# A change to a kernel

A Trainium2 kernel in raw Bass. Each change is traced through the code before it is run; then its result is given, and at the end why.

## The inputs

From the reference program:

~~~python
kernel_name = 'mk_gnn_preln_d2_gnn_r32_1899d2'
~~~

The reference program's inputs, by name, type and shape:

~~~text
x: float32 [3125, 64]
src: int32 [103125]
dst: int32 [103125]
edge_weight: float32 [103125]
L0_gnn_W0: float32 [64, 64]
L0_gnn_b0: float32 [64]
L0_gnn_W1: float32 [64, 64]
L0_gnn_b1: float32 [64]
L1_gnn_W1: float32 [128, 128]
L1_gnn_b1: float32 [128]
L1_gnn_W2: float32 [128, 64]
L1_gnn_b2: float32 [64]
~~~

## The kernel

This version passes the check below. Parts that the changes do not touch are left out, as marked.

~~~python
import math
import concourse.bass as bass
from concourse import mybir
from contextlib import ExitStack
N = 3125
F = 64
HID = 128
E = 103125
PN = 125
NB = N // PN
TE = 128
GT = 17
# ... lines 13 to 18 left out
NS = 128
FIELDS = 5
CB = 7
EB = 26
DB = EB // 2
TURNS = (NG - 1) // 2
CHUNKS = [range(b, min(b + CB, NB)) for b in range(0, NB, CB)]
W = 72
HW = W // 2
HR = 3 * HW
NV = -(-N // W)
NW = N + W
SECOND = 6
EARLY = 8
# ... lines 33 to 40 stand in the diff
WHOLE = 12582912.0
assert OWN >= GE
MIN_NORM = 1e-15
MAXNORM = 1.0 - 0.004
ATANH_MAXNORM = math.atanh(MAXNORM)
ARENA = 30280
ARTANH = [1.0 / k for k in (13, 11, 9, 7, 5, 3)]
SMALL = 0.3
def gnn_kernel(nc, x, src_t, dst_t, w_t, w0T, b0, w1T, b1, W1, eb1, W2, eb2, out):
    f32, bf16, i32 = mybir.dt.float32, mybir.dt.bfloat16, mybir.dt.int32
    ALU = mybir.AluOpType
    ACT = mybir.ActivationFunctionType
    X = mybir.AxisListType.X
    ctx = ExitStack()
    with ctx:
# ... lines 56 to 60 left out
        p_d = nc.dram_tensor("p_table", (N, HID), f32, kind="Internal").ap()
        qf_d = nc.dram_tensor("q_full", (N, HID), f32, kind="Internal").ap()
        slot_d = nc.dram_tensor("slot_rows", (NG + AHEAD, 2 * EB * NS), bf16, kind="Internal").ap()
        a_d = nc.dram_tensor("adjacency", (NG, 128, NB * W), f32, kind="Internal").ap()
        q_d = nc.dram_tensor("q_table", (NW, 3 * HID), bf16, kind="Internal").ap()
# ... lines 66 to 68 left out
        x_sb = sb("x_sb", [PN, NB, F])
        A = sb("A", [PN, NB, F])
# ... lines 71 to 73 left out
        B = Bw[0:PN, :].rearrange("p (b f) -> p b f", b=NB)
        C = Cw[0:PN, :].rearrange("p (b f) -> p b f", b=NB)
        HT = HTw[0:F + 1, 0:NB * PN].rearrange("f (b p) -> f b p", b=NB)
        aggTw = sb("aggTw", [128, NW])
        RT = sb("RT", [HID, NW])
# ... lines 79 to 81 left out
        W1a = sb("W1a", [F, HID])
        W1b = sb("W1b", [F + 1, HID])
        W1ab = sb("W1ab", [F + 1, HID])
        W2_sb = sb("W2_sb", [HID, F])
        yb = sb("yb", [128, 2, F])
        ZQ = sb("ZQ", [W, 3 * HID], bf16)
# ... lines 88 to 93 left out
        before = sb("before", [128, 128], bf16)
        rampi = sb("rampi", [128, 128], i32)
        ramp = sb("ramp", [128, 128])
        rampb = sb("rampb", [128, 128], bf16)
        ramp1b = sb("ramp1b", [128, W], bf16)
# ... lines 99 to 118 left out
        arena = sb("arena", [128, ARENA])
        at = [0]
        def carve(words, dt=f32, parts=128):
            at[0] += words
            assert at[0] <= ARENA, at[0]
            view = arena[0:parts, at[0] - words:at[0]]
            return view if dt == f32 else view.bitcast(dt)
        BK = [carve(GT * DB, bf16).rearrange("p (t b) -> p t b", b=EB) for _ in range(2)]
        S1 = [carve(GTP * NS // 2, bf16).rearrange("p (s t) -> p s t", t=GTP) for _ in range(2)]
        GF = [carve(GT * FIELDS * DB, bf16).rearrange("p (t f b) -> p t f b", f=FIELDS, b=EB)
              for _ in range(2)]
        OS = [carve(NB * 64, bf16).rearrange("p (b n) -> p b n", b=NB) for _ in range(2)]
        OD = carve(NB * HW, bf16).rearrange("p (b w) -> p b w", w=W)
        WD = [carve(3 * NB * HW, bf16).rearrange("p (c b w) -> p c b w", c=3, w=W) for _ in range(2)]
        AB = [carve(NB * W).rearrange("p (b w) -> p b w", w=W) for _ in range(2)]
        kept = at[0] - 2 * NB * W
        starts = list(range(0, kept - NB * W + 1, NB * W)) + list(range(at[0], ARENA - NB * W + 1, NB * W))
        assert len(starts) >= SECOND + EARLY
        ABS = [arena[:, i:i + NB * W].rearrange("p (b w) -> p b w", w=W) for i in starts[0:SECOND + EARLY]]
        OC = [Cw[:, i * GT * HW:(i + 1) * GT * HW].bitcast(bf16).rearrange("p (t w) -> p t w", w=W) for i in range(2)]
        offb = [Cw[:, 2 * GT * HW + i * GT:2 * GT * HW + (i + 1) * GT].bitcast(bf16).rearrange("p (t d) -> p t d", d=2)
                for i in range(2)]
        fieldT = carve(TILES * FIELDS, bf16).rearrange("p (t f d) -> p t f d", f=FIELDS, d=2)
        bktT = carve(TILES, bf16).rearrange("p (t d) -> p t d", d=2)
        rankT = carve((NG + AHEAD) * GTP // 2, bf16)
        slot_of = carve(NS * GTP // 2, bf16).rearrange("p (s t) -> p s t", t=GTP)
        minus = carve(64, bf16)[0:1, :]
        third = [carve(NB) for _ in range(2)]
        at[0] = 0
        PQ = carve(NB * HID)[0:PN].rearrange("p (b h) -> p b h", h=HID)
# ... lines 149 to 167 stand in the diff
            OT0,
            (HTw[0:HR, 0:NB * NS // 2], HTw[0:HR, NB * NS // 2:NB * NS]))]
        src_bc, dst_bc = Bw[:, :].bitcast(bf16), Cw[0:112, :].bitcast(bf16)
        at[0] = early
# ... lines 172 to 178 stand in the diff
        srcI = arena[:, TILES:2 * TILES].bitcast(i32)
        u = [arena[:, i * TILES:(i + 1) * TILES] for i in range(2, 6)]
        ui = arena[:, 6 * TILES:7 * TILES].bitcast(i32)
        PS = ctx.enter_context(nc.psum_tensor("PS", [128, 4096], f32))
        MU = PS[0:PN, 0:NB * F].rearrange("p (b f) -> p b f", b=NB)
        def bank(n):
            return PS[:, 512 * n:512 * n + 512]
        prefix_ps = bank(0)[:, 0:GT * EB].rearrange("p (t b) -> p t b", b=EB)
        slots_ps = bank(1)[:, 0:FIELDS * EB].rearrange("p (f b) -> p f b", b=EB)
        agg_ps = bank(2)[:, 0:W]
        row_t_ps = bank(3)[0:2 * EB, 0:NS]
        agg2_ps = [bank(4 + k)[:, 0:W] for k in range(2)]
        cnt_ps = [bank(2 + k)[:, 0:W] for k in range(2)]
        blocks_ps = [bank(4 + c)[:, 0:len(bs) * W].rearrange("p (b w) -> p b w", w=W)
                     for c, bs in enumerate(CHUNKS)]
        any_ps = bank(6)[:, 0:W]
        rs_ps = bank(7)[:, 0:W]
        pq_ps = [bank(c)[0:PN, :].rearrange("p (b h) -> p b h", h=HID)[:, 0:len(bs), :] for c, bs in enumerate(QUADS)]
        ts_ps = [bank(q).rearrange("p (b h) -> p b h", h=HID)[:, 0:len(bs), :] for q, bs in enumerate(QUADS)]
# ... lines 198 to 200 left out
        sums_ps = [PS[0:PN, o:o + NB * F].rearrange("p (b f) -> p b f", b=NB) for o in (2048, 2048 - F)]
# ... lines 202 to 221 left out
        p_stored, q3_set, q_stored = sem("p_stored"), sem("q3_set"), sem("q_stored")
# ... lines 223 to 229 left out
        def counts(name, n=1):
            made = [sem(f"{name}{i}") for i in range(n)]
            loop_sems.extend(made)
            return made if n > 1 else made[0]
        def nth(i):
            return i + 1 + PRIMED
        primed = sem("primed")
        bucket_set, field_set, prefix_done, rank_set, slot1_set, slots_done, slots_set = (
            counts(n) for n in ("bucket_set", "field_set", "prefix_done", "rank_set", "slot1_set", "slots_done",
                                "slots_set"))
        dst1_set, onehots_set, third_set = counts("dst1_set"), counts("onehots_set"), counts("third_set")
        blocks_done, blocks_set = (counts(n, len(CHUNKS)) for n in ("blocks_done", "blocks_set"))
        applied, added = counts("applied"), counts("added")
        saved = counts("saved")
        a_stored = sem("a_stored")
        a_in = [sem(f"a_in{k}") for k in range(SECOND + EARLY)]
        applied2, added2, counted, cdloc_set, cone_set = (counts(n) for n in (
            "applied2", "added2", "counted", "cdloc_set", "cone_set"))
        rt_added = counts("rt_added")
        bc_in = sem("bc_in")
# ... lines 250 to 256 stand in the diff
            "any_idx", "any_gathered", "any_gathered_q"))
        any_rows, any_dloc, any_onehot, any_sum, any_added, any_qidx = (
            [counts(f"{n}{i}_") for i in range(3)] for n in (
                "any_rows", "any_dloc", "any_onehot", "any_sum", "any_added", "any_qidx"))
        qf_stored, any_cleared = sem("qf_stored"), sem("any_cleared")
        block = ctx.enter_context(nc.Block())
        def groups(eng, body):
            body(0, 0, 0)
            with eng.Fori(0, PAIRS) as j:
                body(2 * j + 1, 1, j)
                body(2 * j + 2, 0, j + 1)
            if NG % 2 == 0:
                body(NG - 1, 1, PAIRS)
        def turns(eng, body):
            body(0, 0)
            body(1, 1)
            with eng.Fori(1, TURNS) as j:
                body(2 * j, 0)
# ... lines 275 to 283 stand in the diff
            return isinstance(g, int) and g == NG - 1
        def from_third(g):
            return not (isinstance(g, int) and g < 2)
        def second_groups(eng, body):
            for g in range(SECOND):
                body(g, g, 0, g % 2)
            rounds = LOOPED // SECOND
            with eng.Fori(1, rounds) as j:
                for r in range(SECOND):
                    body(SECOND * j + r, r, j, r % 2)
            for g in range(rounds * SECOND, LOOPED):
                body(g, g % SECOND, g // SECOND, g % 2)
            for g in range(LOOPED, NG - 2):
# ... lines 297 to 305 left out
        def _(sp):
            def by_sixteens(dest, source):
                return [(dest[ps], source[ps]) for ps in (slice(0, 112), slice(112, PN))]
# ... lines 309 to 388 left out
            with sp.If(fast == 0):
# ... lines 390 to 393 left out
                sp.dma_start(qf_d.rearrange("(p b) f -> p b f", b=NB), QF).then_inc(qf_stored, 16)
# ... lines 395 to 397 left out
            def load_q(dest, base, done):
                for part in range(3):
                    sp.dma_start(dest[HW * part:HW * part + HW, :, :],
                                 q_d[bass.ds(base, W), HID * part:HID * part + HID]
# ... lines 402 to 411 left out
            with sp.If(fast == 1):
                for c, bs in enumerate(QUADS):
                    sp.wait_ge(q3_set, c + 1)
                    b = slice(bs[0], bs[-1] + 1)
                    for d, s in by_sixteens(q_d[0:N, :].rearrange("(p b) f -> p b f", b=NB)[:, b, :]
                                            .rearrange("p b f -> p (b f)"),
                                            Q3[:, b, :, :].rearrange("p b c h -> p (b c h)")):
                        sp.dma_start(d, s).then_inc(q_stored, 16)
                sp.wait_ge(q_stored, 32 * len(QUADS))
# ... lines 421 to 423 left out
            for n, b in ((2, slice(0, 16)), (len(EIGHTS), slice(16, NB))):
# ... lines 425 to 430 left out
        def _(pool):
# ... lines 432 to 435 left out
            pool.iota(vtabi[:, :], [[W, NV]], base=0, channel_multiplier=0).then_inc(consts_set, 1)
# ... lines 437 to 460 left out
            pool.tensor_scalar(u[1], u[1], WHOLE, None, ALU.subtract).then_inc(src_step, 1)
# ... lines 462 to 464 left out
            pool.tensor_tensor(u[0], u[0], u[2], ALU.subtract).then_inc(src_set, 1)
# ... lines 466 to 487 left out
                                .then_inc(any_gathered_q[i], 16)
            fast = in_order(pool, 1)
            for l in range(2):
                if l == 1:
                    with pool.If(fast == 1):
                        pool.wait_ge(folded_ps, len(FOLDS))
                        pool.wait_ge(rows_ps, 1)
                        pool.memset(degree, 0.0).then_inc(agg_cleared, 1)
                        pool.memset(aggTw[:, :], 0.0).then_inc(agg_cleared, 1)
                with pool.If(fast == 0):
                    pool.wait_ge(xt_stored, 16 * (l + 1))
                    any_gather(l, xt_d, G)
            with pool.If(fast == 0):
# ... lines 501 to 515 stand in the diff
        def _(sc):
            done = {"asked": 0, "answers": 0, "squares": 0}
            def answer(fn):
                done["asked"] += 1
                done["answers"] += 1
                sc.wait_ge(asked, done["asked"])
                nc.scalar.activation(ans[0:PN, :], arg[0:PN, :], fn).then_inc(answered, 1)
            def answer_tanh():
                answer(ACT.Sqrt)
                sc.wait_ge(answered, done["answers"])
                done["answers"] += 1
                nc.scalar.activation(arg[0:PN, :], ans[0:PN, :], ACT.Tanh).then_inc(answered, 1)
            def square(dst, source):
                done["squares"] += 1
                sc.wait_ge(square_asked, done["squares"])
                nc.scalar.activation(dst, source, ACT.Square).then_inc(square_set, 1)
            def copy_ht(e):
                for c, bs in enumerate(QUADS):
                    sc.wait_ge(ht_ps, len(QUADS) * e + c + 1)
                    ps = bank(c)[0:F, 0:PN * len(bs)].rearrange("f (b p) -> f b p", p=PN)
                    nc.scalar.activation(HT[0:F, bs[0]:bs[-1] + 1, :], ps, ACT.Copy).then_inc(ht_quad, 1)
            def take_slots(g, k):
                sc.wait_ge(slots_done, nth(g))
                sc.wait_ge(onehots_set, nth(g - 2))
                nc.scalar.activation(slot_dst[:, bass.ds(g, 1), :, :].rearrange("p g b d -> p (g b) d"),
                                     slots_ps[:, 1, 0:NB].unsqueeze(2).broadcast_to([128, NB, 2]), ACT.Copy)
                nc.scalar.activation(third[k], slots_ps[:, 4, 0:NB], ACT.Copy)
                nc.scalar.activation(slots[k][:, :, :, :].rearrange("p f b d -> p (f b) d"),
                                     slots_ps.rearrange("p f b -> p (f b)").unsqueeze(2)
                                     .broadcast_to([128, FIELDS * EB, 2]), ACT.Copy).then_inc(slots_set, 1)
            def third_weights(g, k):
# ... lines 547 to 549 left out
                for bs in CHUNKS[1:]:
                    for b in bs:
                        last = nc.scalar.activation(WD[k][:, 2, b, :], OD[:, b, :], ACT.Copy, scale=third[k][:, b:b + 1])
                    last.then_inc(third_set, 1)
            def take_rows(g, k):
                sc.wait_ge(row_done, nth(g))
                sc.wait_ge(row_saved, nth(g - 2))
                nc.scalar.activation(slot_row[k][:, :], row_t_ps, ACT.Copy).then_inc(row_set, 1)
            def evict(g, k, n):
# ... lines 559 to 563 left out
                for c, bs in enumerate(CHUNKS):
                    sc.wait_ge(blocks_done[c], nth(g))
                    nc.scalar.activation(AB[k][:, bs[0]:bs[-1] + 1, :], blocks_ps[c], ACT.Copy)\
                        .then_inc(blocks_set[c], 1)
            def twice(table):
                return table.unsqueeze(2).broadcast_to([128, TILES, 2])
            sc.wait_ge(src_in, 16)
            nc.scalar.activation(u[0], srcI, ACT.Copy).then_inc(src_cast, 1)
            sc.wait_ge(dst_in, 16)
            nc.scalar.activation(dstT[:, :], dstI, ACT.Copy).then_inc(dst_set, 1)
            sc.wait_ge(w_in, 16)
            nc.scalar.activation(fieldT[:, :, 2, :], twice(wT[:, :]), ACT.Copy).then_inc(w_first, 1)
# ... lines 576 to 584 left out
            nc.scalar.activation(fieldT[:, :, 3, :], twice(u[3]), ACT.Copy).then_inc(w_second, 1)
            sc.wait_ge(src_set, 1)
            nc.scalar.activation(fieldT[:, :, 0, :], twice(u[1]), ACT.Copy).then_inc(fields_set, 1)
            sc.wait_ge(off_set, 1)
            nc.scalar.activation(fieldT[:, :, 1, :], twice(offT[:, :]), ACT.Copy, bias=1.0).then_inc(fields_set, 1)
            answer(ACT.Sqrt)
            answer_tanh()
            for l in range(2):
# ... lines 593 to 606 left out
                if l == 0:
                    for i, (c, n) in enumerate(FOLDS):
                        sc.wait_ge(folded_ps, i + 1)
                        nc.scalar.activation(HT[0:F, :, c // NB:(c + n) // NB],
                                             fold_ps[i][:, 0:n].rearrange("f (p b) -> f b p", b=NB),
                                             ACT.Relu).then_inc(ht_set, 1)
                square(B[:, :, :], sums_ps[l])
                if l == 1:
                    nc.scalar.activation(C[:, :, :], sums_ps[l], ACT.Relu).then_inc(relu_squared, 1)
# ... lines 616 to 624 left out
            with sc.If(fast == 0):
                for c in range(len(QUADS)):
                    sc.wait_ge(q_ps, c + 1)
                    nc.scalar.activation(quad(QF, c), pq_ps[c], ACT.Copy).then_inc(q_set, 1)
                    sc.wait_ge(q_set, c + 1)
                    sc.sem_inc(q_read, 1)
                for c in range(len(QUADS)):
                    sc.wait_ge(p_ps, c + 1)
                    nc.scalar.activation(quad(PQ, c), pq_ps[c], ACT.Copy).then_inc(p_set, 1)
                    sc.wait_ge(p_set, c + 1)
                    sc.sem_inc(p_rest, 1)
            with sc.If(fast == 1):
                for c in range(len(QUADS) + 1):
                    if c < len(QUADS):
                        sc.wait_ge(q_ps, c + 1)
                        nc.scalar.activation(quad(Q3, c)[:, :, 0, :], pq_ps[c], ACT.Copy).then_inc(q_first, 1)
                    if c:
                        sc.wait_ge(q_read, c)
                        nc.scalar.activation(quad(Q3, c - 1)[:, :, 1, :], quad(RQ, c - 1), ACT.Copy)\
                            .then_inc(q_second, 1)
                for c in range(len(QUADS) + 1):
                    if c < len(QUADS):
                        sc.wait_ge(p_ps, c + 1)
                        nc.scalar.activation(quad(P3, c)[:, :, 0, :], pq_ps[c], ACT.Copy).then_inc(p_first, 1)
                    if c:
                        sc.wait_ge(p_rest, c)
                        nc.scalar.activation(quad(P3, c - 1)[:, :, 1, :], quad(RP, c - 1), ACT.Copy)\
                            .then_inc(p_second, 1)
            for c, bs in enumerate(QUADS):
                sc.wait_ge(self_ps, c + 1)
                nc.scalar.activation(RT[:, 0:N].rearrange("f (p b) -> f b p", b=NB)[:, bs[0]:bs[-1] + 1, :],
# ... lines 656 to 672 stand in the diff
                turns(sc, relu)
        @block.vector
        def _(ve):
            n_vec = [0]
            n_ask, n_answer = [0], [0]
            n_square = [0]
            def link(ins):
                n_vec[0] += 1
                ins.then_inc(vec, 1)
                ve.wait_ge(vec, n_vec[0])
            def post(expr):
                n_ask[0] += 1
                expr.then_inc(asked, 1)
# ... lines 686 to 696 left out
            P_ = slice(0, PN)
# ... lines 698 to 703 left out
            def each(i):
                return row(i).unsqueeze(1).broadcast_to([PN, 2, NB])
# ... lines 706 to 719 left out
            def wide(r, b=slice(0, NB)):
                return r[:, b].unsqueeze(2).broadcast_to([PN, b.stop - b.start, F])
            def layer_norm(dst, source):
                for b in PIECES:
                    link(ve.tensor_reduce(row(T1)[:, b], source[:, b, :], X, ALU.add))
                for b in PIECES:
                    link(ve.scalar_tensor_tensor(dst[:, b, :], wide(row(T1), b), -1.0 / F, source[:, b, :],
                                                 ALU.mult, ALU.add))
                    ask_square()
                for i, b in enumerate(PIECES):
# ... lines 730 to 733 left out
                for b in PIECES:
                    link(ve.scalar_tensor_tensor(dst[:, b, :], dst[:, b, :], 0.0, wide(row(T1), b), ALU.max, ALU.mult))
                    ve.sem_inc(norm_in, 1)
            def linear(l):
                y = yb[P_, l, :].unsqueeze(1).broadcast_to([PN, NB, F])
# ... lines 739 to 795 left out
            ve.tensor_copy(ramp[:, :], rampi[:, :])
            link(ve.tensor_copy(rampb[:, :], rampi[:, :]))
            ve.tensor_copy(ramp1b[:, :], ramp[:, 1:1 + W])
            ve.tensor_copy(slot_of, rampb[:, 0:NS].unsqueeze(2).broadcast_to([128, NS, GTP]))
            ve.tensor_copy(colp[:, :], colpi[:, :])
            link(ve.tensor_copy(vtab[:, :], vtabi[:, :]))
            for a in range(2):
                ts(halfp[:, 2 + a:3 + a], colp[:, :], float((a + 1) * HW), ALU.is_ge, -float(HW), ALU.mult)
            tt(halfp[:, 2:3], halfp[:, 2:3], halfp[:, 3:4], ALU.add)
            tt(halfp[:, 0:1], halfp[:, 2:3], colp[:, :], ALU.add)
            ts(halfp[:, 1:2], halfp[:, 0:1], float(HW), ALU.add)
# ... lines 807 to 810 left out
            def twice(table):
                return table.unsqueeze(2).broadcast_to([128, TILES, 2])
# ... lines 813 to 816 left out
            ve.tensor_tensor(u[3], wT[:, :], fieldT[:, :, 2, 0], ALU.subtract).then_inc(rest_set, 1)
# ... lines 818 to 822 left out
            ve.tensor_tensor(offT[:, :].rearrange("p (g t) -> p g t", t=GT),
                             dstT[:, :].rearrange("p (g t) -> p g t", t=GT),
                             basef[:, :].unsqueeze(2).broadcast_to([128, NG + AHEAD, GT]), ALU.subtract)\
                .then_inc(off_set, 1)
            ve.wait_ge(off_set, 1)
            ts(u[2], offT[:, :], float(W), ALU.is_lt)
# ... lines 829 to 834 left out
            tt(fieldT[:, :, 4, :], twice(u[3]), fieldT[:, :, 3, :], ALU.subtract)
            ve.wait_ge(base_ps, 2)
            link(ve.tensor_scalar(flag[:, 1:2], PS[:, 3072:3073], float(E), None, ALU.is_equal))
# ... lines 838 to 846 left out
            tt(yb[P_, :, :], yb[P_, :, :], rows[P_, T, 0:2].unsqueeze(2).broadcast_to([PN, 2, F]), ALU.mult)
# ... lines 848 to 851 left out
            def pairs(ap, n):
                return ap.rearrange("p (n d) -> p n d", d=2).unsqueeze(1).broadcast_to([128, n, ap.shape[1] // 2, 2])
            def bucket_edges(g, k):
                ve.wait_ge(prefix_done, nth(g - 2))
                ve.wait_ge(field_set, nth(g - 2))
                nc.vector.tensor_tensor(BK[k].rearrange("p t (b d) -> p t b d", d=2), pairs(rampb[:, 0:EB], GT),
                                        bktT[:, bass.ds(g * GT, GT), :].unsqueeze(2).broadcast_to([128, GT, DB, 2]),
                                        ALU.is_equal).then_inc(bucket_set, 1)
            def edge_fields(g, k):
# ... lines 861 to 863 left out
                nc.vector.tensor_tensor(GF[k].rearrange("p t f (b d) -> p t f b d", d=2),
                                        BK[k].rearrange("p t (b d) -> p t b d", d=2).unsqueeze(2).broadcast_to(shape),
                                        fieldT[:, bass.ds(g * GT, GT), :, :].unsqueeze(3).broadcast_to(shape),
# ... lines 867 to 871 left out
            def rank_onehots(g, k):
                ve.wait_ge(slots_done, nth(g - 2))
                ve.wait_ge(rank_set, nth(g))
                nc.vector.tensor_tensor(S1[k], slot_of,
                                        rankT[:, bass.ds(g * GTP, GTP)].unsqueeze(1).broadcast_to([128, NS, GTP]),
                                        ALU.is_equal).then_inc(slot1_set, 1)
            def slot_destinations(g, k):
                ve.wait_ge(slots_set, nth(g))
                ve.wait_ge(third_set, nth(3 * g - 1))
                nc.vector.tensor_tensor(OD.rearrange("p b (w d) -> p b w d", d=2), pairs(ramp1b[:, :], NB),
                                        slots[k][:, 1, 0:NB, :].unsqueeze(2).broadcast_to([128, NB, HW, 2]),
                                        ALU.is_equal).then_inc(dst1_set, 1)
            def slot_sources(g, k):
                ve.wait_ge(blocks_done[-1], nth(g - 2))
                nc.vector.tensor_tensor(OS[k].rearrange("p b (n d) -> p b n d", d=2), pairs(rampb[:, :], NB),
                                        slots[k][:, 0, 0:NB, :].unsqueeze(2).broadcast_to([128, NB, 64, 2]),
                                        ALU.is_equal)
            def slot_weights(g, k):
                ve.wait_ge(dst1_set, nth(g))
                for c, n in ((2, CB), (0, NB), (1, NB)):
                    last = nc.vector.tensor_tensor(
                        WD[k][:, c, 0:n].rearrange("p b (w d) -> p b w d", d=2),
                        OD[:, 0:n].rearrange("p b (w d) -> p b w d", d=2),
                        slots[k][:, 2 + c, 0:n, :].unsqueeze(2).broadcast_to([128, n, HW, 2]), ALU.mult)
                last.then_inc(onehots_set, 1)
            def add_sums(g):
# ... lines 898 to 900 left out
                win = aggTw[:, bass.ds(base, W)]
# ... lines 902 to 936 left out
            def second_layer():
                def count_onehots(g, k):
                    ve.wait_ge(counted, nth(g - 2))
                    nc.vector.tensor_copy(offb[k], offT[:, bass.ds(g * GT, GT)].unsqueeze(2)
                                          .broadcast_to([128, GT, 2])).then_inc(cdloc_set, 1)
                    ve.wait_ge(cdloc_set, nth(g))
                    shape = [128, GT, HW, 2]
                    nc.vector.tensor_tensor(OC[k].rearrange("p t (w d) -> p t w d", d=2),
                                            rampb[:, 0:W].rearrange("p (w d) -> p w d", d=2).unsqueeze(1)
                                            .broadcast_to(shape),
                                            offb[k].unsqueeze(2).broadcast_to(shape),
                                            ALU.is_equal).then_inc(cone_set, 1)
                def body(g, at_k, n, k):
# ... lines 950 to 954 left out
                    win = aggTw[:, bass.ds(base, W)]
                    nc.vector.tensor_tensor(win, win, agg2_ps[k], ALU.add).then_inc(added2, 1)
                    ve.wait_ge(counted, nth(g))
                    win = degree[:, bass.ds(base, W)]
# ... lines 959 to 962 left out
            def any_order(i):
# ... lines 964 to 974 left out
                with ve.Fori(0, NG) as g:
# ... lines 976 to 983 left out
                    if i == 2:
                        nc.vector.tensor_tensor(GP[0], GP[0], GP[1], ALU.add).then_inc(any_dloc[i], 1)
                        ve.wait_ge(any_dloc[i], (NV + 1) * g + 1 + PRIMED)
                        nc.vector.tensor_scalar(H0, GP[0], 0.0, None, ALU.max).then_inc(any_rows[i], 1)
                    else:
                        nc.vector.tensor_tensor(M[:, :, 0:F], G, wT[:, cols].unsqueeze(2)
                                                .broadcast_to([128, GT, F]), ALU.mult).then_inc(any_rows[i], 1)
                    with ve.Fori(0, NV) as v:
                        n = g * NV + v
                        ve.wait_ge(any_onehot[i], nth(n - 1))
                        nc.vector.tensor_scalar(dloc[0][:, :], dstT[:, cols], vtab[:, bass.ds(v, 1)], None,
                                                ALU.subtract).then_inc(any_dloc[i], 1)
                        ve.wait_ge(any_dloc[i], nth(n + (g + 1 if i == 2 else 0)))
                        ve.wait_ge(any_sum[i], nth(n - 1))
                        for t in range(GT):
                            last = nc.vector.tensor_scalar(O0[:, t, :], ramp[:, 0:W], dloc[0][:, t:t + 1],
                                                           None, ALU.is_equal)
# ... lines 1001 to 1003 left out
                        if i < 2:
                            win = degree[0:1, bass.ds(v * W, W)]
                            nc.vector.tensor_tensor(win, win, any_ps[F:F + 1, :], ALU.add)
                        win = dest[:, bass.ds(v * W, W)]
                        nc.vector.tensor_tensor(win, win, source, ALU.add).then_inc(any_added[i], 1)
                ve.wait_ge(any_added[i], nth(NG * NV - 1))
            def answer_ranks():
                ve.wait_ge(ranks_ps, 1)
                link(ve.tensor_scalar(flag[:, 4:5], ranks_flag_ps, 128.0, None, ALU.is_equal))
# ... lines 1013 to 1058 left out
            link(ve.tensor_copy(row(Z), PS[0:PN, 3584:3584 + NB]))
            ts(row(Z), row(Z), 1.0, ALU.add, 1.0, ALU.max)
            link(ve.reciprocal(row(Z), row(Z)))
            tt(x_sb[:, :, :], x_sb[:, :, :], b2b[P_, :].unsqueeze(1).broadcast_to([PN, NB, F]), ALU.add)
            link(ve.memset(RT[:, N:NW], 0.0))
            def quad(table, c):
                return table[:, QUADS[c][0]:QUADS[c][-1] + 1]
            def source_onehots(g, k):
                ve.wait_ge(bc_in, 32 * (g + 1))
                if from_third(g):
                    ve.wait_ge(s_t_done, nth(len(QUADS) * (g - 1) - 1))
                nc.vector.tensor_scalar(OTs[k].rearrange("p b s -> p (b s)"), src_bc[0:PN, :], colp[0:PN, :], None,
                                        ALU.is_equal).then_inc(s_source_set, 1)
            def destination_onehots(k, a):
                return nc.vector.tensor_scalar(OTd[k][a].rearrange("p b s -> p (b s)"), dst_bc[0:HR, :],
                                               halfp[0:HR, 2 + a:3 + a], None, ALU.is_equal)
# ... lines 1075 to 1092 stand in the diff
                    last = destination_onehots(0, a)
                last.then_inc(s_spread_set, 1)
                for c in range(len(QUADS) + 1):
                    if c < len(QUADS):
                        ve.wait_ge(q_first, c + 1)
                        ve.tensor_tensor(quad(RQ, c), pq_ps[c], quad(Q3, c)[:, :, 0, :], ALU.subtract)\
                            .then_inc(q_read, 1)
                    if c:
                        ve.wait_ge(q_second, c)
                        ve.tensor_tensor(quad(Q3, c - 1)[:, :, 2, :], quad(RQ, c - 1), quad(Q3, c - 1)[:, :, 1, :],
                                         ALU.subtract).then_inc(q3_set, 1)
                for c in range(len(QUADS) + 1):
                    if c < len(QUADS):
                        ve.wait_ge(p_first, c + 1)
                        ve.tensor_tensor(quad(RP, c), pq_ps[c], quad(P3, c)[:, :, 0, :], ALU.subtract)\
                            .then_inc(p_rest, 1)
                    if c:
                        ve.wait_ge(p_second, c)
                        ve.tensor_tensor(quad(P3, c - 1)[:, :, 2, :], quad(RP, c - 1), quad(P3, c - 1)[:, :, 1, :],
                                         ALU.subtract).then_inc(p3_set, 1)
                ve.wait_ge(p3_set, len(QUADS))
                ve.wait_ge(q3_set, len(QUADS))
            with ve.If(fast == 0):
                ve.wait_ge(self_set, len(QUADS))
            def add_messages(g):
                base = window(ve, g)
                ve.wait_ge(s_sum_done, nth(g))
                ve.wait_ge(rt_added, nth(g - 1))
                win = RT[:, bass.ds(base, W)]
                nc.vector.tensor_tensor(win, win, rs_ps, ALU.add).then_inc(rt_added, 1)
            def add_step(g, k):
                ahead = not is_last(g)
                if from_third(g):
# ... lines 1126 to 1132 stand in the diff
                    if ahead and q == 1:
# ... lines 1134 to 1142 stand in the diff
                add_messages(NG - 2)
                add_messages(NG - 1)
                ve.wait_ge(rt_added, nth(NG - 1))
            with ve.If(fast == 0):
                any_order(2)
            ve.sem_inc(fin_ps, 1)
            for c, bs in enumerate(EIGHTS):
                b = slice(bs[0], bs[-1] + 1)
                ve.wait_ge(fin_ps, c + 2)
                tt(A[:, b, :], MU[:, b, :], wide(row(Z))[:, b, :], ALU.mult)
                ve.tensor_tensor(A[:, b, :], A[:, b, :], x_sb[:, b, :], ALU.add).then_inc(fin_set, 1)
        @block.tensor
        def _(pe):
            mm = nc.tensor.matmul
            node_halves = (slice(0, F), slice(F, PN))
            halves = (slice(0, F), slice(F, HID))
            def transposes(e):
                for c, bs in enumerate(QUADS):
                    if bs[0] in (p.start for p in PIECES):
                        pe.wait_ge(norm_in, len(PIECES) * e + (1 if bs[0] == 0 else 2))
                    for i, b in enumerate(bs):
                        last = nc.tensor.transpose(bank(c)[0:F, PN * i:PN * i + PN], A[:, b, :], ident[0:PN, 0:PN])
                    last.then_inc(ht_ps, 1)
            def product(weights, by_quad):
                for c, bs in enumerate(QUADS):
                    if by_quad:
                        pe.wait_ge(ht_quad, c + 1)
                    for b in bs:
                        for ps in node_halves:
                            last = mm(MU[ps, b, :], HT[0:F, b, ps], weights, start=True, stop=True)
# ... lines 1173 to 1175 left out
            mm(PS[:, 3584:3584 + NG + AHEAD], ones[0:1, :], dstT[0:1, :].rearrange("p (g t) -> p g t", t=GT)[:, :, 0],
# ... lines 1177 to 1181 left out
            mm(PS[:, 3072:3073], ones[:, :], flag[:, 0:1], start=True, stop=True).then_inc(base_ps, 1)
            pe.wait_ge(primed, 1)
            def prefix(g, k):
                pe.wait_ge(bucket_set, nth(g))
                pe.wait_ge(rank_set, nth(g - 1))
                mm(prefix_ps, before[:, :], BK[k], start=True, stop=False)
                mm(prefix_ps, minus, onesb[0:1, 0:EB].unsqueeze(1).broadcast_to([1, GT, EB]), start=False, stop=False)
                for d in range(1, GT):
                    last = mm(prefix_ps[:, d:GT, :], onesb[:, :], BK[k][:, 0:GT - d, :], start=False,
                              stop=(d == GT - 1))
                last.then_inc(prefix_done, 1)
            def fill_slots(g, k):
# ... lines 1194 to 1196 left out
                for t in range(GT):
                    last = mm(slots_ps, S1[k][:, :, t], GF[k][:, t, :, :], start=(t == 0), stop=(t == GT - 1))
                last.then_inc(slots_done, 1)
            def blocks(g, k):
                pe.wait_ge(onehots_set, nth(g))
                for c, bs in enumerate(CHUNKS):
# ... lines 1203 to 1205 left out
                    for i, b in enumerate(bs):
                        for part in range(3):
                            last = mm(blocks_ps[c][:, i, :], OS[k][:, b, :], WD[k][:, part, b, :],
                                      start=(part == 0), stop=(part == 2))
                    last.then_inc(blocks_done[c], 1)
            def slot_rows(g, k):
                pe.wait_ge(slots_set, nth(g))
                pe.wait_ge(row_set, nth(g - 1))
                mm(row_t_ps, slots[k][:, 0:2, :, 0].rearrange("p f b -> p (f b)"), identb[:, :], start=True, stop=True)\
                    .then_inc(row_done, 1)
            def apply(done, sums, adjacency, pieces=False):
                for b in range(NB):
                    if pieces and b in (p.start for p in PIECES):
                        pe.wait_ge(xt_set, len(PIECES) + (1 if b == 0 else 2))
                    half = slice(F * (b % 2), F * (b % 2) + F)
                    last = mm(sums[half, :], A[:, b, :], adjacency[0:PN, b, :], start=(b < 2), stop=(b >= NB - 2))
# ... lines 1222 to 1226 left out
            def sum_flags():
                pe.wait_ge(ranks_set, 1)
                mm(ranks_flag_ps, ones[:, :], flag[:, 3:4], start=True, stop=True).then_inc(ranks_ps, 1)
# ... lines 1230 to 1236 left out
            def second_body(g, at_k, n, k):
# ... lines 1238 to 1245 left out
                for t in range(GT):
                    quarter = slice(32 * (t % 4), 32 * (t % 4) + 32)
                    last = mm(cnt_ps[k][quarter, :], onesb[:, 0:32], OC[k][:, t, :], start=(t < 4), stop=(t >= GT - 4))
                last.then_inc(counted, 1)
            def any_order(i):
                with pe.Fori(0, NG) as g:
                    with pe.Fori(0, NV) as v:
# ... lines 1253 to 1256 left out
                        for t in range(GT):
                            last = mm(any_ps if i == 2 else any_ps[0:F + 1, :],
                                      H0[:, t, :] if i == 2 else M[:, t, :], O0[:, t, :],
                                      start=(t == 0), stop=(t == GT - 1))
                        last.then_inc(any_sum[i], 1)
            for l in range(2):
# ... lines 1263 to 1284 left out
                if l == 0:
                    for i, (c, n) in enumerate(FOLDS):
                        mm(fold_ps[i][:, 0:n], ident2[:, :], aggTw[:, c:c + n], start=True, stop=True)\
                            .then_inc(folded_ps, 1)
                    pe.wait_ge(ht_set, 3)
                for b in range(NB):
                    for ps in node_halves:
                        last = mm(sums_ps[l][ps, b, :], blocks[:, b, ps], ident2[:, :], start=True, stop=True)
# ... lines 1293 to 1296 left out
            for b in range(NB):
                for ps in node_halves:
                    last = mm(PS[ps, 3584 + b:3585 + b], degree[:, 0:N].rearrange("f (p b) -> f b p", b=NB)[:, b, ps],
# ... lines 1300 to 1302 left out
            for c, bs in enumerate(QUADS):
                pe.wait_ge(ht_quad, len(QUADS) + c + 1)
                for i, b in enumerate(bs):
                    for ps in node_halves:
                        last = mm(pq_ps[c][ps, i, :], HT[:, b, ps], W1b[:, :], start=True, stop=True)
                last.then_inc(q_ps, 1)
            for c, bs in enumerate(QUADS):
                pe.wait_ge(q_read, c + 1)
                for i, b in enumerate(bs):
                    for ps in node_halves:
                        last = mm(pq_ps[c][ps, i, :], HT[0:F, b, ps], W1a[:, :], start=True, stop=True)
                last.then_inc(p_ps, 1)
            for c, bs in enumerate(QUADS):
                pe.wait_ge(p_rest, c + 1)
                o = bank(c)[:, 0:PN * len(bs)]
                for half in halves:
                    last = mm(o[half, :], W1ab[:, half], HT[:, bs[0]:bs[-1] + 1, :].rearrange("f b p -> f (b p)"),
                              start=True, stop=True)
                last.then_inc(self_ps, 1)
            def spread(g, k):
                pe.wait_ge(s_spread_set, nth(g))
                pe.wait_ge(qs_in[k], 24 * (g - k) + 48)
                for q, bs in enumerate(QUADS):
                    if not from_second(g):
# ... lines 1327 to 1334 stand in the diff
                            mm(ps, OTs[k][:, b, :], P3[:, b, part, :], start=(part == 0), stop=False)
                        for a in range(2):
                            last = mm(ps, OTd[k][a][:, b, :], qs[k][:, a, :], start=False, stop=(a == 1))
                    last.then_inc(s_t_done, 1)
            def sum_messages(g, k):
                if not (isinstance(g, int) and g == 0):
# ... lines 1341 to 1358 stand in the diff
                    spread(g + 1, 1 - k)
                sum_messages(g, k)
            with pe.If(fast == 1):
                pe.wait_ge(p3_set, len(QUADS))
                spread(0, 0)
                turns(pe, sum_step)
            with pe.If(fast == 0):
                pe.wait_ge(self_set, len(QUADS))
                any_order(2)
            pe.wait_ge(fin_ps, 1)
            for bs in EIGHTS:
                for b in bs:
                    for ps in node_halves:
                        last = mm(MU[ps, b, :], RT[:, 0:N].rearrange("f (p b) -> f b p", b=NB)[:, b, ps], W2_sb[:, :],
                                  start=True, stop=True)
                last.then_inc(fin_ps, 1)
def kernel(**inputs):
# ... lines 1376 to 1381 left out
    given = [
        ("x", inputs["x"]), ("src", tiles(inputs["src"], np.arange(TILES * TE - E) % N)), ("dst", tiles(inputs["dst"], -1)),
# ... lines 1384 to 1399 left out
~~~

## The check

Each version is built for the chip and then run in the instruction-level simulator with its race detector on. The run must end, and the outputs must be finite and agree with the reference within bounds. A version can fail by a data race, a semaphore race, a deadlock, NaN or inf, wrong values, a read of memory that it has not written, or a refusal by the build. The simulator fills memory that was never written with NaN and refuses most reads of bytes that still belong to an earlier tile.

## Change 1, to the kernel above

~~~diff
--- before.py
+++ after.py
@@ -33,8 +33,7 @@
 LOOPED = NG - EARLY - 2
 PRIMED = 2
 QUADS = [range(b, min(b + 4, NB)) for b in range(0, NB, 4)]
-SPLIT = (0, 1, 2, 3, 4)
-NSPLIT = 4 * len(SPLIT)
+LOWS = len(QUADS) - 1
 PIECES = [slice(0, 16), slice(16, NB)]
 EIGHTS = [range(b, min(b + 8, NB)) for b in range(0, NB, 8)]
 OWN = 4096.0
@@ -149,19 +148,21 @@
         P3 = carve(NB * 3 * HID // 2, bf16, PN).rearrange("p (b c h) -> p b c h", c=3, h=HID)
         GP = [carve(GT * HID).rearrange("p (t h) -> p t h", h=HID) for _ in range(2)]
         early = at[0]
+        FREE = 2 * GT * HID - 27 * HID
         Hs = [arena[:, 0:NB * HID].rearrange("p (b h) -> p b h", h=HID),
-              carve(NB * HID).rearrange("p (b h) -> p b h", h=HID)]
-        H0 = Hs[1][:, 0:GT, :]
+              arena[:, early - FREE:early - FREE + NB * HID].rearrange("p (b h) -> p b h", h=HID)]
+        H0 = carve(NB * HID).rearrange("p (b h) -> p b h", h=HID)[:, 0:GT, :]
         O0 = carve(GT * W).rearrange("p (t w) -> p t w", w=W)
         at[0] += NB * 3 * HID // 2 - NB * HID - GT * W
         qs = [arena[0:HR, early - GT * HID * 2 + (25 + i) * HID:early - GT * HID * 2 + (26 + i) * HID].bitcast(bf16)
               .rearrange("p (a h) -> p a h", h=HID) for i in range(2)]
         OTs = [carve(NB * NS // 2, bf16, PN).rearrange("p (b s) -> p b s", s=NS) for _ in range(2)]
-        Os = [carve((NB - NSPLIT) * W).rearrange("p (b w) -> p b w", w=W) for _ in range(2)]
-        OB = [carve(NSPLIT * HW, bf16).rearrange("p (b w) -> p b w", w=W) for _ in range(2)]
+        OB = [arena[:, early - FREE + NB * HID + i * NB * HW:early - FREE + NB * HID + (i + 1) * NB * HW].bitcast(bf16)
+              .rearrange("p (b w) -> p b w", w=W) for i in range(2)]
         end = at[0]
-        RQ = arena[0:PN, end:end + NB * HID].rearrange("p (b h) -> p b h", h=HID)
-        H3 = [carve(NSPLIT * 3 * HID // 2, bf16).rearrange("p (b c h) -> p b c h", c=3, h=HID) for _ in range(2)]
+        RQ, RP = (arena[0:PN, end + i * NB * HID:end + (i + 1) * NB * HID].rearrange("p (b h) -> p b h", h=HID)
+                  for i in range(2))
+        H3 = [carve(NB * 3 * HID // 2, bf16).rearrange("p (b c h) -> p b c h", c=3, h=HID) for _ in range(2)]
         OT0 = [arena[0:HR, early - GT * HID * 2 + i * NB * NS // 2:early - GT * HID * 2 + (i + 1) * NB * NS // 2]
                for i in range(2)]
         OTd = [[v.bitcast(bf16).rearrange("p (b s) -> p b s", s=NS) for v in pair] for pair in (
@@ -172,7 +173,6 @@
         Q3 = carve(NB * 3 * HID // 2, bf16, PN).rearrange("p (b c h) -> p b c h", c=3, h=HID)
         at[0] = end - NB * HID
         QF = carve(NB * HID, parts=PN).rearrange("p (b h) -> p b h", h=HID)
-        RP = QF
         G = GP[0][:, 0:GTP // 2, :].rearrange("p t (a f) -> p (t a) f", a=2)[:, 0:GT, :]
         M = H0.rearrange("p t h -> p (t h)")[:, 0:GT * (F + 1)].rearrange("p (t f) -> p t f", t=GT)
         dstI = arena[:, 0:TILES].bitcast(i32)
@@ -250,7 +250,8 @@
         qs_in = [sem(f"qs_in{k}") for k in range(2)]
         s_source_set, s_spread_set, s_onehot_set, s_t_done, s_relu_set, s_sum_done = (counts(n) for n in (
             "s_source_set", "s_spread_set", "s_onehot_set", "s_t_done", "s_relu_set", "s_sum_done"))
-        s_rest_set, s_mid_set, s_low_set = (counts(n) for n in ("s_rest_set", "s_mid_set", "s_low_set"))
+        s_rest_set, s_mid_set, s_low_set, s_last_set = (counts(n) for n in (
+            "s_rest_set", "s_mid_set", "s_low_set", "s_last_set"))
         row_done, row_set, row_saved = (counts(n) for n in ("row_done", "row_set", "row_saved"))
         row_stored, p3_set = sem("row_stored"), sem("p3_set")
         any_idx, any_gathered, any_gathered_q = ([sem(f"{n}{i}") for i in range(3)] for n in (
@@ -275,9 +276,8 @@
                 body(2 * j + 1, 1)
             for g in range(2 * TURNS, NG):
                 body(g, g % 2)
-        def split_slot(q):
-            i = SPLIT.index(q)
-            return i, slice(4 * i, 4 * i + 4)
+        def quad_at(q):
+            return slice(QUADS[q][0], QUADS[q][-1] + 1)
         def from_second(g):
             return not (isinstance(g, int) and g == 0)
         def is_last(g):
@@ -501,15 +501,12 @@
                 pool.wait_ge(p_stored, 32)
                 pool.wait_ge(qf_stored, 16)
                 any_gather(2, p_d, GP[0])
-            def low(g, k, q):
-                i, at_b = split_slot(q)
-                pool.wait_ge(s_mid_set, nth(len(SPLIT) * g + i))
-                nc.gpsimd.tensor_tensor(H3[k][:, at_b, 2, :], Hs[k][:, 4 * q:4 * q + 4, :], H3[k][:, at_b, 1, :],
-                                        ALU.subtract).then_inc(s_low_set, 1)
             def low_parts(g, k):
                 pool.wait_ge(s_sum_done, nth(g - 2))
-                for q in SPLIT:
-                    low(g, k, q)
+                for q in range(LOWS):
+                    pool.wait_ge(s_mid_set, nth(len(QUADS) * g + q))
+                    nc.gpsimd.tensor_tensor(H3[k][:, quad_at(q), 2, :], Hs[k][:, quad_at(q), :],
+                                            H3[k][:, quad_at(q), 1, :], ALU.subtract).then_inc(s_low_set, 1)
             with pool.If(fast == 1):
                 turns(pool, low_parts)
         @block.scalar
@@ -656,17 +653,17 @@
                                      bank(c)[:, 0:PN * len(bs)].rearrange("f (b p) -> f b p", p=PN),
                                      ACT.Relu).then_inc(self_set, 1)
             def middle(g, k, q):
-                i, at_b = split_slot(q)
-                sc.wait_ge(s_rest_set, nth(len(SPLIT) * g + i))
-                nc.scalar.activation(H3[k][:, at_b, 1, :], Hs[k][:, 4 * q:4 * q + 4, :], ACT.Copy).then_inc(s_mid_set, 1)
+                sc.wait_ge(s_rest_set, nth(len(QUADS) * g + q))
+                nc.scalar.activation(H3[k][:, quad_at(q), 1, :], Hs[k][:, quad_at(q), :], ACT.Copy)\
+                    .then_inc(s_mid_set, 1)
             def relu(g, k):
                 sc.wait_ge(s_sum_done, nth(g - 2))
-                for q, bs in enumerate(QUADS):
+                for q in range(len(QUADS)):
                     sc.wait_ge(s_t_done, nth(len(QUADS) * g + q))
-                    whole = H3[k][:, split_slot(q)[1], 0, :] if q in SPLIT else Hs[k][:, bs[0]:bs[-1] + 1, :]
-                    nc.scalar.activation(whole, ts_ps[q], ACT.Relu).then_inc(s_relu_set, 1)
-                    if q - 1 in SPLIT:
+                    nc.scalar.activation(H3[k][:, quad_at(q), 0, :], ts_ps[q], ACT.Relu).then_inc(s_relu_set, 1)
+                    if q:
                         middle(g, k, q - 1)
+                middle(g, k, len(QUADS) - 1)
             with sc.If(fast == 1):
                 sc.wait_ge(q_stored, 32 * len(QUADS))
                 sc.wait_ge(p3_set, len(QUADS))
@@ -1075,18 +1072,19 @@
             def sum_onehots(g, k):
                 ve.wait_ge(s_sum_done, nth(g - 2))
                 dst = slot_dst[:, bass.ds(g, 1), :, :].rearrange("p g b d -> p (g b) d")
-                pair, plain = [128, NSPLIT, HW, 2], [128, NB - NSPLIT, W]
+                pair = [128, NB, HW, 2]
                 nc.vector.tensor_tensor(OB[k].rearrange("p b (w d) -> p b w d", d=2),
                                         ramp1b[:, :].rearrange("p (w d) -> p w d", d=2).unsqueeze(1).broadcast_to(pair),
-                                        dst[:, 0:NSPLIT, :].unsqueeze(2).broadcast_to(pair), ALU.is_equal)
-                nc.vector.tensor_tensor(Os[k], ramp[:, 1:1 + W].unsqueeze(1).broadcast_to(plain),
-                                        dst[:, NSPLIT:NB, 0].unsqueeze(2).broadcast_to(plain),
-                                        ALU.is_equal).then_inc(s_onehot_set, 1)
+                                        dst.unsqueeze(2).broadcast_to(pair), ALU.is_equal).then_inc(s_onehot_set, 1)
             def rest(g, k, q):
-                i, at_b = split_slot(q)
                 ve.wait_ge(s_relu_set, nth(len(QUADS) * g + q))
-                nc.vector.scalar_tensor_tensor(Hs[k][:, 4 * q:4 * q + 4, :], ts_ps[q], 0.0, H3[k][:, at_b, 0, :],
+                nc.vector.scalar_tensor_tensor(Hs[k][:, quad_at(q), :], ts_ps[q], 0.0, H3[k][:, quad_at(q), 0, :],
                                                ALU.max, ALU.subtract).then_inc(s_rest_set, 1)
+            def last_low(g, k):
+                q = LOWS
+                ve.wait_ge(s_mid_set, nth(len(QUADS) * g + q))
+                nc.vector.tensor_tensor(H3[k][:, quad_at(q), 2, :], Hs[k][:, quad_at(q), :], H3[k][:, quad_at(q), 1, :],
+                                        ALU.subtract).then_inc(s_last_set, 1)
             with ve.If(fast == 1):
                 source_onehots(0, 0)
                 for a in range(2):
@@ -1126,7 +1124,7 @@
                     add_messages(g - 2)
                 if ahead:
                     source_onehots(g + 1, 1 - k)
-                for q in SPLIT:
+                for q in range(len(QUADS)):
                     rest(g, k, q)
                     if ahead and q < 2:
                         last = destination_onehots(1 - k, q)
@@ -1134,9 +1132,11 @@
                         last.then_inc(s_spread_set, 1)
                 if ahead:
                     sum_onehots(g + 1, 1 - k)
+                last_low(g, k)
                 if isinstance(g, int) and g == 1:
                     ve.wait_ge(self_set, len(QUADS))
             with ve.If(fast == 1):
+                ve.wait_ge(q_stored, 32 * len(QUADS))
                 sum_onehots(0, 0)
                 ve.wait_ge(self_ps, len(QUADS))
                 turns(ve, add_step)
@@ -1327,8 +1327,7 @@
                         pe.wait_ge(self_set, q + 1)
                     if from_second(g):
                         pe.wait_ge(s_relu_set, nth(len(QUADS) * (g - 1) + q))
-                    if from_second(g) and q in SPLIT:
-                        pe.wait_ge(s_rest_set, nth(len(SPLIT) * (g - 1) + SPLIT.index(q)))
+                        pe.wait_ge(s_rest_set, nth(len(QUADS) * (g - 1) + q))
                     for e, b in enumerate(bs):
                         ps = ts_ps[q][:, e, :]
                         for part in range(3):
@@ -1341,18 +1340,14 @@
                     pe.wait_ge(rt_added, nth(g - 1))
                 pe.wait_ge(s_onehot_set, nth(g))
                 for q, bs in enumerate(QUADS):
-                    if q in SPLIT:
-                        i, at_b = split_slot(q)
-                        pe.wait_ge(s_low_set, nth(len(SPLIT) * g + i))
-                        for b in range(at_b.start, at_b.stop):
-                            for part in range(3):
-                                mm(rs_ps, H3[k][:, b, part, :], OB[k][:, b, :], start=(b == 0 and part == 0), stop=False)
+                    if q < LOWS:
+                        pe.wait_ge(s_low_set, nth(LOWS * g + q))
                     else:
-                        pe.wait_ge(s_relu_set, nth(len(QUADS) * g + q))
-                        for b in bs:
-                            for half in halves:
-                                last = mm(rs_ps[half, :], Hs[k][:, b, half], Os[k][:, b - NSPLIT, :], start=False,
-                                          stop=(b == NB - 1))
+                        pe.wait_ge(s_last_set, nth(g))
+                    for b in bs:
+                        for part in range(3):
+                            last = mm(rs_ps, H3[k][:, b, part, :], OB[k][:, b, :], start=(b == 0 and part == 0),
+                                      stop=(b == NB - 1 and part == 2))
                 last.then_inc(s_sum_done, 1)
             def sum_step(g, k):
                 if not is_last(g):
~~~

### Trace

1. Hunks in order.
 - Constants: `SPLIT`/`NSPLIT` give way to `LOWS = len(QUADS) - 1`. With NB = 25, `QUADS` has 7 entries (the last is block 24), so LOWS = 6.
 - Arena: `Hs[1]`, `H0`, `OB`, `RQ`, `RP` and `H3` move or grow; `Os` goes; `RP = QF` goes.
 - Semaphores: `s_last_set` is new, made by `counts`.
 - `split_slot` is replaced by `quad_at`.
 - Pool: low parts for q 0..5.
 - Scalar: bf16 relu for all quads, and a `middle` for all 7.
 - Vector: `OB` covers 25 blocks, `rest` covers all quads, `last_low` is new, and there is a new wait on `q_stored`.
 - Tensor: `spread` waits `s_rest_set` for all q; `sum_messages` uses three bf16 parts for every block.

2. Arena words. PQ is 0..3200 and P3 is 3200..8000. GP is two times 2176, so 8000..12352, and `early` = 12352. FREE = 4352 - 3456 = 896. OT0 takes 8000..11200. The qs buffers take 11200..11328 and 11328..11456. `Hs[1]` starts at early - FREE = 11456, exactly at the end of qs[1], and ends at 14656. OB[0] is 14656..15556 and OB[1] is 15556..16456.

3. Carves continue: H0 12352..15552, O0 15552..16776, the skip of 376 gives 17152, OTs 17152..20352, `end` = 20352. H3 is two times 4800: 20352..25152 and 25152..29952. The limit is 30280, so 328 words (1312 bytes) per partition remain. RQ is 20352..23552 and RP is 23552..26752. Q3 is 12352..17152, ending where OTs begins. QF is 17152..20352. The assertion in `carve` holds.

4. Does OB overwrite live Q3? OB[0] lies wholly inside Q3, which the sync engine's DMAs read into `q_d`. The first writer is `sum_onehots(0, 0)`. It is now preceded by `ve.wait_ge(q_stored, 32 * len(QUADS))` = 224, and each of 7 quads issues two DMAs of 16, 224 in all. The Trainium skill says the full increment means the data landed, so the reads are over. Scalar's writes into Q3 were waited for through `q_first` and `q_second`, Vector's own through `q3_set`. Closed. `OB[1]` and `Hs[1]` are written later on Vector, behind the same wait.

5. Could that wait hang? The stores need only `q3_set`, which Vector raised earlier and waited for itself. Nothing printed between makes them depend on later Vector work. The lines left out of the sync block cannot be followed.

6. Does H3[0] overwrite RQ or RP while live? The first H3 write is Scalar's relu(0, 0), after `q_stored` and `p3_set` reach their totals. `q_stored` depends on every `q3_set`, the last read of RQ; `p3_set` = 7 follows the last read of RP. Closed. RP no longer aliases OTs[0], which is already filled by `source_onehots(0, 0)`: RP starts 3200 words above the end of OTs.

7. Does the slow path still hold? H0 (17 blocks, 12352..14528), O0, QF and PQ are disjoint, GP stays below 12352. `M` lies within H0. RQ, RP, Hs, OB and H3 are used only under fast == 1. Closed.

8. Semaphore counts, nth(i) = i + 3 with 2 primed. Scalar raises `s_mid_set` 7 times a group. Group 0: q = 0 needs 3, q = 6 needs 9. Pool waits 3..8 and raises `s_low_set` 6 times; Tensor waits nth(6g + q), 3..8. Group 1: mid 10..16, low 9..14, all matching. `last_low` waits nth(7g + 6) and raises `s_last_set` once; Tensor waits nth(g). `s_rest_set` rises 7 times and is waited at nth(7g + q). Each counter is raised by one engine in the loop. The new one joins `loop_sems` through `counts`, like its neighbours; the priming lines are left out.

9. Cycle check at middle group g. Tensor's order is spread(g), sum(g-1), spread(g+1), sum(g). Vector in `add_step(g)` runs `add_messages(g-2)`, one-hots for g+1, rest 0..6, `sum_onehots(g+1)`, `last_low(g)`. `sum_onehots(g+1)` waits for sum(g-1), which needs `s_last_set` of g-1, posted at the end of `add_step(g-1)`, and `rt_added` of g-2, posted at the start of `add_step(g)`. Neither lies after the wait. `last_low(g)` waits for middle(g, 6), which needs rest(g, 6), already issued. Scalar's middle of q - 1 needs rest(q-1), which needs relu(q-1), issued earlier. spread(g+1) needs rest of g only. Last group: no spread is due, `last_low` still runs and sum(NG-1) gets its count. First group: `s_sum_done` nth(-2) = 1 is met by priming. No cycle.

10. Reuse of H3[k] and Hs[k] two groups on. Scalar starts relu(g) after sum(g-2), which waited for low and last parts of g-2. rest(g, q) follows `s_relu_set` of g, so the earlier readers of Hs by Scalar, Pool and Vector are transitively finished. Pool waits for sum(g-2) itself. `last_low` gets the order through `s_mid_set`. OB[1-k] is guarded by sum(g-1) in `sum_onehots`.

11. Same-engine read after write: `last_low` reads Hs quad 6, written by rest on Vector. Is completion ensured? The chain rest, `s_rest_set`, middle, `s_mid_set` ensures it, as the Trainium skill requires a semaphore here rather than queue order.

12. PSUM: ts_ps[q] are banks 0..6. Scalar reads bank q, then Vector after `s_relu_set`; Scalar is by then at bank q+1. spread(g+1) writes bank q after both `s_relu_set` and the now universal `s_rest_set`, covering the new reads of banks 5 and 6. Bank 7 is rs_ps, kept apart from `add_messages` by `rt_added`.

13. Values and shapes. `H3[k][:, b, part, :]` is [128,128] bf16 against OB [128,72]; one start at b = 0, part 0, and one stop at b = 24, part 2: 75 matmuls in one group. All 75 blocks and parts are written: part 0 by relu, 1 by middle, 2 by Pool for blocks 0..23 and Vector for block 24. Destinations up to 72 are exact in bf16. Quad 6 slices are [128,1,128] on every operand. Three bf16 parts keep about fp32 precision. Pool touches only SBUF.

14. No fault stands. The riskiest access is OB[0] inside Q3, closed by the new `q_stored` wait; the layout of Hs[1] against qs[1] closes at word 11456. What remains is the left-out sync and priming lines. The forecast is a pass.

Verdict before the run: it passes the check (chance of passing: 89 in 100).

### Result

The version passed the check. It also gave the right result on a Trainium2 chip.

## Why change 1 passed

A near version produced NaN or inf:

~~~text
NonfiniteError: unnamed has 1 nonfinite elements, 0.010850694444444444%
~~~

From that version to this one:

~~~diff
--- before.py
+++ after.py
@@ -161,5 +161,6 @@
               .rearrange("p (b w) -> p b w", w=W) for i in range(2)]
         end = at[0]
-        RQ = arena[0:PN, end:end + NB * HID].rearrange("p (b h) -> p b h", h=HID)
+        RQ, RP = (arena[0:PN, end + i * NB * HID:end + (i + 1) * NB * HID].rearrange("p (b h) -> p b h", h=HID)
+                  for i in range(2))
         H3 = [carve(NB * 3 * HID // 2, bf16).rearrange("p (b c h) -> p b c h", c=3, h=HID) for _ in range(2)]
         OT0 = [arena[0:HR, early - GT * HID * 2 + i * NB * NS // 2:early - GT * HID * 2 + (i + 1) * NB * NS // 2]
@@ -173,5 +174,4 @@
         at[0] = end - NB * HID
         QF = carve(NB * HID, parts=PN).rearrange("p (b h) -> p b h", h=HID)
-        RP = QF
         G = GP[0][:, 0:GTP // 2, :].rearrange("p t (a f) -> p (t a) f", a=2)[:, 0:GT, :]
         M = H0.rearrange("p t h -> p (t h)")[:, 0:GT * (F + 1)].rearrange("p (t f) -> p t f", t=GT)
~~~

The easiest place to break was `RP`, the residual table Vector writes while splitting P. `source_onehots(0, 0)` fills `OTs[0]` before that loop. Dropping `Os` and moving `OB` below leaves `OTs` at 17152..20352, directly under `end`. `QF`, at `end - NB * HID`, covers exactly the same words.

The near version kept `RP = QF`. Its `ve.tensor_tensor(quad(RP, c), ...)` therefore wrote fp32 residuals over the finished bf16 one-hots, which `spread(0, 0)` then reads as `OTs[k][:, b, :]`. The writes are ordered, so no race arises. The operand is simply garbage.

The message names no instruction. Its 0.01085% is 1 of 9216, the size of a [128, 72] tile such as `rs_ps`, so the bad value likely surfaced in the first message sum.

This version puts `RP` at 23552..26752, inside `H3`, whose first write waits for `p3_set` at 7. In the earlier passing kernel `Os` and `OB` added 2160 words below `end`. `QF` was 19312..22512, clear of `OTs[0]` (17152..18752); it touched only `OTs[1]`, `Os` and `OB`, all filled later.

The deciding rule comes from the code: a scratch alias must miss every buffer already filled and still to be read.

The trace in hindsight. The forecast was right. Step 6 decided it: it closes `RP` against `OTs[0]`, which is filled before the split, and against the first `H3` write.

Step 6, "RP no longer aliases OTs[0]": false, since in the earlier kernel `RP` was 19312..22512 and `OTs[0]` 17152..18752. Of the two `OTs` it overlapped only `OTs[1]`, by 1040 words; the rest lay over `Os` and `OB`. The alias existed only in the near version.

Step 1 lists `H0` among the views that "move or grow": false. It starts at word 12352 with 17 blocks in both versions; only its definition changed.

Step 9, "spread(g+1) needs rest of g only": false. It also waits for `s_spread_set`, `qs_in[k]` and `s_relu_set`. The first is raised within Vector's step g, before `sum_onehots`, so no cycle follows.

Steps 5 and 8 lean on left-out sync and priming lines. The pass settles both doubts.

To carry over. When carved buffers between a live table and a mark such as `end` are removed, recompute every alias placed backwards from that mark and compare it with tables already filled and not yet read.
